# A change to a kernel

A Trainium2 kernel in raw Bass. Each change is traced through the code before it is run; then its result is given, and at the end why.

## The inputs

The reference program's inputs, by name, type and shape:

~~~text
x: float32 [8, 256, 256]
ctx_1024: float32 [8, 256, 256]
L0_attn_Wqkv: float32 [768, 256]
L0_attn_bqkv: float32 [768]
L0_attn_Wo: float32 [256, 256]
L0_attn_bo: float32 [256]
L0_xattn_Wq: float32 [256, 256]
L0_xattn_bq: float32 [256]
L0_xattn_Wk: float32 [256, 256]
L0_xattn_bk: float32 [256]
L0_xattn_Wv: float32 [256, 256]
L0_xattn_bv: float32 [256]
L0_xattn_gamma: float32 [256]
L0_xattn_beta: float32 [256]
L0_ffn_w_router: float32 [256, 8]
L0_ffn_wi: float32 [8, 256, 1024]
L0_ffn_wo: float32 [8, 1024, 256]
~~~

## The kernel

This version passes the check below. Parts that the changes do not touch are left out, as marked.

~~~python
from contextlib import ExitStack
import concourse.bass as bass
from concourse import mybir
F32 = mybir.dt.float32
BF16 = mybir.dt.bfloat16
U32 = mybir.dt.uint32
ALU = mybir.AluOpType
ACT = mybir.ActivationFunctionType
AX = mybir.AxisListType.X
P = 128
B, T, D = 8, 256, 256
H, HD, WIN = 16, 16, 64
C = D // P
HC = H // C
QT = T // P
NT = B * QT
G = H // 4
# ... lines 18 to 20 left out
KR = 6 * HD
MR = 3
KEYS0 = {"s": 192, "c": 256}
JOBS = 3 * G
E, TOPK, CAP, F = 8, 2, 160, 1024
GROUPS = 2
GB = B // GROUPS
GT = NT // GROUPS
# ... lines 29 to 31 left out
NG = E * TOPK * GT
# ... lines 33 to 36 left out
BAD = 4096.0
NEG = -3.0e38
EPS = 1e-5
UNITS = [("s", 0), ("s", 1), ("s", 2), ("s", 3), ("c", 0), ("s", 4), ("c", 1), ("s", 5), ("c", 2), ("s", 6), ("c", 3), ("s", 7),
         ("c", 4), ("c", 5), ("c", 6), ("c", 7)]
UNIT_OF = {u: k for k, u in enumerate(UNITS)}
PAIRS = 4
TOK = 3
X1S = 4
WSLOTS = 4
XES = 5
# ... lines 48 to 54 stand in the diff
    return JOBS * k + (2 if k >= 4 else 0)
def in_order():
    plan = []
    def add(slot, name, k, n=0):
        plan.append((slot, len(plan), name, k, n))
    for k, (layer, b) in enumerate(UNITS):
        n0 = first_slot(k)
# ... lines 62 to 74 stand in the diff
            for at, name in ((-19, "KC"), (-18, "CK"), (-11.5, "XC"), (-10.2, "QC"), (-9.2, "SC"), (10, "VC"),
                             (33.3, "FQ"), (34.4, "R1"), (35.2, "L1"), (36.4, "R2"), (37.2, "L2"), (38, "XS"), (38.5, "XR"), (40, "RT")):
# ... lines 77 to 87 stand in the diff
        add(at, "LD", i)
    for i in range(CLEARS):
        add(44 + 5 * i, "CL", i)
    for n in range(GROUPS):
        end = first_slot(UNIT_OF[("c", (n + 1) * GB - 1)]) + 41
        for at, name in ((0, "GA"), (1, "GP"), (2, "GC"), (3, "GD")):
            add(end + at, name, n)
        for i in range(TOPK * GT):
            add(end + 3.1 + 0.75 * i, "GS", n, i)
    begin = [195, 203, 210]
    while len(begin) < len(PASSES) + 1:
# ... lines 99 to 113 left out
    for c in range(GB):
        add(begin[E] + 4.2 + 0.1 * c, "FL", 0, c)
        for at, name in ((2.6, "FM"), (2.8, "FR"), (4.5, "FF"), (4.6, "FN"), (4.9, "FS")):
            add(begin[E + 1 + c] + at, name, 0, c)
        add(begin[-1] + 1.6 + 0.01 * c, "FL", 1, c)
        for at, name in ((0, "FM"), (0.1, "FR"), (1.3, "FF"), (1.4, "FN"), (1.5, "FS")):
            add(begin[-1] + 2 + c + at, name, 1, c)
    return [seg[2:] for seg in sorted(plan)]
PLAN = in_order()
WORK_SEGS = ("QS", "KS", "VS", "KC", "XC", "QC", "VC", "FQ", "XR", "RT", "MT", "YA", "YB", "Y2", "WO", "GP", "XT", "H0", "H1", "H2", "EY")
WB = 3
# ... lines 125 to 130 left out
def attention_and_experts(nc: bass.Bass, a, out):
    with ExitStack() as ctx:
        def sb(name, shape, dt=F32):
            return ctx.enter_context(nc.sbuf_tensor(name, shape, dt))
        def sem(name):
            return ctx.enter_context(nc.semaphore(name))
        def sems(name, n):
            return [sem(f"{name}{i}") for i in range(n)]
# ... lines 139 to 154 left out
        ws = sb("ws", [P, C, 3 * D])
        woT = sb("woT", [P, C, D])
        wc = {n: sb(f"w{n}_c", [P, C, D]) for n in "qkv"}
        bias = sb("bias", [P, 4 * C])
        rows = sb("rows", [P, 5, D])
        bv = {"s": rows[:, 0, :], "c": rows[:, 1, :]}
        bo, gamma, beta = (rows[:, i, :] for i in (2, 3, 4))
        wr = sb("wr", [P, C, 8])
        xres = sb("xres", [P, NT, ROW])
        xT = sb("xT", [P, TOK, C, T])
        cT = sb("cT", [P, TOK, C, T])
        fq = sb("fq", [P, X1S, C, T])
        fk = sb("fk", [P, C, T])
        resq = sb("resq", [P, C, T])
        res_sk = sb("res_sk", [P, C, T])
        resk = sb("resk", [P, C, T])
        parts = {k: sb(f"parts_{k}", [P, 2, 3, C, T], BF16) for k in "qk"}
        PAIR_U = H * T
        arena = sb("arena", [P, PAIRS * PAIR_U])
        stack = {}
        for i in range(PAIRS):
            for n, side in enumerate("qk"):
                at = i * PAIR_U + n * PAIR_U // 2
                stack[side, i] = arena[:, at:at + PAIR_U // 2].bitcast(BF16).rearrange("p (h t) -> p h t", h=H)
        vone = {layer: sb(f"v_{layer}", [P, 2, QT, H, 32]) for layer in "sc"}
        negm = sb("negm", [P, 2, QT, H])
        rm = sb("rm", [P, QT, H])
        mp = sb("mp", [P, 2, QT, P], BF16)
        mT = sb("mT", [MR * H, 2, T], BF16)
        probs = sb("probs", [P, 2, 4, 384])
        yT = sb("yT", [P, G, T])
        rec = sb("rec", [P, QT, H])
        ynat = {layer: sb(f"ynat_{layer}", [P, QT, D]) for layer in "sc"}
        yn_T = sb("yn_T", [P, C, T])
        x1_T = sb("x1_T", [P, C, T])
        x2_T = sb("x2_T", [P, C, T])
        r = {layer: sb(f"r_{layer}", [P, QT, D]) for layer in "sc"}
        stats = {layer: sb(f"stats_{layer}", [P, QT, 6]) for layer in "sc"}
        mv = {layer: sb(f"mv_{layer}", [P, QT, 2]) for layer in "sc"}
        rstd = {layer: sb(f"rstd_{layer}", [P, QT]) for layer in "sc"}
        lnv = {layer: sb(f"lnv_{layer}", [P, QT]) for layer in "sc"}
        newton = sb("newton", [P, QT])
        eps = sb("eps", [P, 1])
        x1 = sb("x1", [P, X1S, QT, D])
# ... lines 199 to 205 stand in the diff
        top, topi, diff, expd = (ranked[:, i, :, :] for i in range(4))
        topi = topi.bitcast(U32)
        esum = sb("esum", [P, NT])
        gates = sb("gates", [P, NT, TOPK])
        idxf = sb("idxf", [P, NT, TOPK])
        choice = sb("choice", [P, GROUPS, NG], BF16)
        before = sb("before", [P, NG])
        pos = sb("pos", [P, GROUPS, TOPK * GT])
        slot = sb("slot", [P, GROUPS, TOPK * GT])
        late = sb("late", [P, GROUPS, TOPK * GT])
        put = sb("put", [P, GROUPS * TOPK * GT], U32)
# ... lines 217 to 223 left out
        for i in range(WSLOTS):
            at = i * PAIR_U
            wi.append(arena[:, at:at + C * F].rearrange("p (c n) -> p c n", c=C))
            wo.append(arena[:, at + C * F:at + PAIR_U].rearrange("p (c n) -> p c n", c=FC))
        hT = [flat(xT, "s c t")[:, 0:FC * CAP].rearrange("p (f t) -> p f t", f=FC), flat(ws, "c n")[:, 0:FC * CAP].rearrange("p (f t) -> p f t", f=FC)]
        xe = [flat(vone["s"], "s t h d")[:, i * 2 * ROW:(i + 1) * 2 * ROW].rearrange("p (t d) -> p t d", t=2) for i in range(3)]
        xe += [flat(parts["q"], "s n c t").bitcast(F32)[:, i * 2 * ROW:(i + 1) * 2 * ROW].rearrange("p (t d) -> p t d", t=2) for i in range(2)]
        xeT = [flat(tile, "c t")[:, 0:C * CAP].rearrange("p (c t) -> p c t", c=C) for tile in (woT, yn_T)]
        ye = [r["s"], ynat["s"]]
        old_ctx = flat(cT, "s c t")
        last_stats = old_ctx[:, 0:NT * 6].rearrange("p (t s) -> p t s", s=6)
        last_mv = old_ctx[:, NT * 6:NT * 8].rearrange("p (t s) -> p t s", s=2)
        last_rstd, last_log, last_newton, last_shift = (old_ctx[:, NT * i:NT * (i + 1)] for i in (8, 9, 10, 11))
        x_dram = nc.dram_tensor("expert_x", [E * GROUPS * CAP, ROW], F32).ap()
        y_dram = nc.dram_tensor("token_y", [TOKENS + P + P // 4, D], F32).ap()
        ws_in = sems("ws_in", 2); bias_in = sem("bias_in"); w_s_v_in = sem("w_s_v_in"); bv_in = sem("bv_in"); rows_in = sem("rows_in"); w_s_o_in = sem("w_s_o_in")
# ... lines 240 to 246 stand in the diff
        byk_full = sems("byk_full", 2); exp_ready = sem("exp_ready")
        pv_full = sem("pv_full"); yT_ready = sem("yT_ready")
        part0 = {side: sem(f"part0_{side}") for side in "qk"}
        split = {side: sem(f"split_{side}") for side in "qk"}
        stacked = {side: sems(f"stacked_{side}", PAIRS) for side in "qk"}
        v_sum = sem("v_sum"); v_ready = sem("v_ready")
        mp_ready = sem("mp_ready"); m_rows = sems("m_rows", 2)
        xb_ready = sem("xb_ready"); ynat_ready = sem("ynat_ready")
        x1_ready = sem("x1_ready"); x1b_ready = sem("x1b_ready"); x2_ready = sem("x2_ready")
        var_ready = {n: sem(f"var_ready_{n}") for n in ("s", "c", "out")}
        lnv_ready = {n: sem(f"lnv_ready_{n}") for n in ("s", "c", "out")}
        rstd_ready = {n: sem(f"rstd_ready_{n}") for n in ("s", "c", "out")}
        dve_seq = sem("dve_seq"); pool_seq = sem("pool_seq")
        routed = sem("routed"); gates_ready = sem("gates_ready"); diff_ready = sem("diff_ready"); expd_ready = sem("expd_ready")
        choice_ready = sem("choice_ready"); ids_ready = sem("ids_ready")
        x2_stored = sem("x2_stored"); numbered = sem("numbered"); pool_cols = sem("pool_cols"); shift_ready = sem("shift_ready"); targets = sem("targets")
# ... lines 263 to 265 left out
        out_ready = sem("out_ready"); out_stored = sem("out_stored")
        def wait(eng, semaphore, value):
            if value > 0:
                eng.wait_ge(semaphore, value)
# ... lines 270 to 273 left out
        def emptied(eng, name, k):
            b, n = WORK_TURN[name, k]
            eng.wait_ge(work_free[b], n + 1)
# ... lines 277 to 282 left out
                f = handlers.get(name)
                if f is not None:
                    layer, b = UNITS[k]
                    f(k, n, layer, b)
        def x_T(b):
            return xT[:, X_SLOT[b], :, :] if X_SLOT[b] < TOK else cT[:, TOK - 1, :, :]
        block = ctx.enter_context(nc.Block())
        @block.sync
        def _(sp):
            sp.dma_start(ws[:, :, 0:D], a["w_s_qk"][:, :, 0:D]).then_inc(ws_in[0], 16)
            sp.dma_start(xT[:, 0, :, :], a["x_T"][0]).then_inc(x_in[0], 16)
# ... lines 294 to 327 stand in the diff
            def XL(k, n, layer, b):
                wait(sp, xb_ready, b - 1)
                sp.dma_start(xres[:, b * QT:(b + 1) * QT, 0:D], a["x"][b].rearrange("(t p) d -> p t d", p=P)).then_inc(xres_in[b % 2], 16)
            def CL(i, n, layer, b):
                if i == 0:
                    sp.wait_ge(zeros_ready, 1)
                sp.dma_start(x_dram.rearrange("(p n) d -> p (n d)", p=P)[:, i * FILL:(i + 1) * FILL], no_rows).then_inc(cleared, 16)
            def LX(k, n, layer, b):
                computed(sp, "VS", UNIT_OF["s", X_BEFORE[b]])
                sp.dma_start(x_T(b), a["x_T"][b]).then_inc(x_in[X_SLOT[b]], 16)
            def LC(k, n, layer, b):
                if b == 2:
                    computed(sp, "VS", UNIT_OF["s", 3])
                else:
                    computed(sp, "VC", UNIT_OF["c", b - TOK])
                sp.dma_start(cT[:, b % TOK, :, :], a["ctx_T"][b]).then_inc(c_in[b % TOK], 16)
            def stack_side(side, k):
                if k >= PAIRS:
                    last_t(sp, k - PAIRS)
                sp.wait_ge(split[side], k + 1)
                for i, part in enumerate(Q_SLOTS if side == "q" else K_SLOTS):
                    sp.dma_start(stack[side, k % PAIRS][i * HD:(i + 1) * HD, :, :], parts[side][:, k % 2, part, :, :])\
                        .then_inc(stacked[side][k % PAIRS], 16)
            def side_q(k, n, layer, b):
                stack_side("q", k)
# ... lines 353 to 362 stand in the diff
                if x == 0:
                    sp.wait_ge(pv_full, G * UNIT_OF["s", B - 1] + G)
                if x % E == 0:
                    for k in range(TOPK):
                        for half in range(2):
                            sp.wait_ge(put_done[k][half], GT // 2 * 16 * (n + 1))
                if x == 3:
                    for k in (14, 15):
                        sp.wait_ge(stacked["q"][k % PAIRS], SIDE * (k // PAIRS + 1))
                if x >= XES:
# ... lines 373 to 375 left out
                sp.dma_start(xe[x % XES][:, 1, :], x_dram[row + P:row + CAP, :].unsqueeze(0).broadcast_to([P // REST, REST, ROW]))\
# ... lines 377 to 392 left out
            walk({"LD": LD, "XL": XL, "CL": CL, "LX": LX, "LC": LC, "SQ": side_q, "SC": side_q, "SK": side_k, "CK": side_k, "MT": MT, "EL": EL, "XS": XS, "FL": FL, "FS": FS})
            sp.wait_ge(out_stored, 16 * B)
        @block.tensor
        def _(pe):
            def work_job(name, k, emit):
                b, n = WORK_TURN[name, k]
                wait(pe, work_free[b], n)
# ... lines 400 to 404 left out
            def by_feature(bank, w, m0, tokens):
                for m in range(C):
                    for c in range(C):
                        last = nc.tensor.matmul(bank[:, m * T:(m + 1) * T], w[:, c, m0 + m * P:m0 + (m + 1) * P], tokens[:, c, :],
                                                start=(c == 0), stop=(c == C - 1))
                return last
            def by_token(bank, w, n0, tokens):
                for t in range(QT):
                    for c in range(C):
                        last = nc.tensor.matmul(bank[:, t * D:(t + 1) * D], tokens[:, c, t * P:(t + 1) * P], w[:, c, n0:n0 + D],
                                                start=(c == 0), stop=(c == C - 1))
                return last
            def QS(k, n, layer, b):
                if b == 0:
                    pe.wait_ge(ws_in[0], 16)
                pe.wait_ge(x_in[X_SLOT[b]], 16 * X_TURN[b])
                work_job("QS", k, lambda bank: by_feature(bank, ws, 0, x_T(b)))
            def KS(k, n, layer, b):
                if b == 0:
                    pe.wait_ge(ws_in[1], 16)
                work_job("KS", k, lambda bank: by_feature(bank, ws, D, x_T(b)))
            def VS(k, n, layer, b):
                if b == 0:
                    pe.wait_ge(w_s_v_in, 16)
                work_job("VS", k, lambda bank: by_token(bank, ws, 2 * D, x_T(b)))
            def KC(k, n, layer, b):
                if b == 0:
                    pe.wait_ge(wc_in["k"], 16)
                pe.wait_ge(c_in[b % TOK], 16 * (b // TOK + 1))
                work_job("KC", k, lambda bank: by_feature(bank, wc["k"], 0, cT[:, b % TOK, :, :]))
            def VC(k, n, layer, b):
                if b == 0:
                    pe.wait_ge(wc_in["v"], 16)
                work_job("VC", k, lambda bank: by_token(bank, wc["v"], 0, cT[:, b % TOK, :, :]))
# ... lines 439 to 442 left out
            def QC(k, n, layer, b):
                if b == 0:
                    pe.wait_ge(wc_in["q"], 16)
                emptied(pe, "XC", k)
                work_job("QC", k, lambda bank: by_feature(bank, wc["q"], 0, x1_T))
            def bank_scores(bank, mask, heads, w, at, emit_pair):
                mw = mask.shape[2]
                nc.tensor.matmul(bank[:, 0:heads * w].rearrange("p (h t) -> p h t", t=w)[:, :, at:at + mw], identb[:, :],
                                 mask[:, :, :].broadcast_to([P, heads, mw]), start=True, stop=False, skip_group_check=True)
                for i in range(heads):
                    lhsT, rhs = emit_pair(i)
                    last = nc.tensor.matmul(bank[:, i * w:(i + 1) * w], lhsT, rhs, start=False, stop=(i == heads - 1), skip_group_check=True)
                return last
            def N(k, j, layer, b):
                q, ks = stack["q", k % PAIRS], stack["k", k % PAIRS]
                if j == 0:
                    if k == 0:
                        pe.wait_ge(ident_ready, 1)
                        pe.wait_ge(masks_ready, 1)
                    pe.wait_ge(stacked["q"][k % PAIRS], SIDE * (k // PAIRS + 1))
                    pe.wait_ge(stacked["k"][k % PAIRS], SIDE * (k // PAIRS + 1))
                job = JOBS * k + j
                wait(pe, nat_free[job % 2], job // 2)
                g, i = divmod(j, 3)
                bank = nat[job % 2]
                if i == 0:
                    h0 = 4 * g
                    last = bank_scores(bank, mq0[layer], 4, P, 0, lambda h: (q[0:KR, h0 + h, 0:P], ks[0:KR, h0 + h, 0:P]))
                else:
                    h0, w = 4 * g + 2 * (i - 1), KEYS0[layer]
                    last = bank_scores(bank, mq1[layer], 2, w, w - mq1[layer].shape[2],
                                       lambda h: (q[0:KR, h0 + h, P:T], ks[0:KR, h0 + h, T - w:T]))
                last.then_inc(nat_full[job % 2], 1)
            def MT(k, n, layer, b):
                pe.wait_ge(mp_ready, k + 1)
                def emit(bank):
                    o = bank[:, :].bitcast(BF16)
                    for t in range(QT):
                        last = nc.tensor.transpose(o[:, t * P:(t + 1) * P], mp[:, k % 2, t, :], identb[:, :])
                    return last
                work_job("MT", k, emit)
# ... lines 484 to 490 stand in the diff
                wait(pe, exp_ready, job - 1)
                g, i = divmod(j, 3)
                bank = byk[job % 2]
                if i < 2:
                    h0, w = 4 * g + 2 * i, KEYS0[layer]
                    last = bank_scores(bank, mk0[layer], 2, w, 0, lambda h: (ks[0:KR + MR, h0 + h, 0:P], q[0:KR + MR, h0 + h, 0:w]))
                else:
                    h0 = 4 * g
                    last = bank_scores(bank, mk1[layer], 4, P, 0, lambda h: (ks[0:KR + MR, h0 + h, P:T], q[0:KR + MR, h0 + h, P:T]))
                last.then_inc(byk_full[job % 2], 1)
            def PV(k, g, layer, b):
                pe.wait_ge(exp_ready, JOBS * k + 3 * g + 3)
                if g == 0:
                    if layer == "s":
                        emptied(pe, "VS", k)
                    else:
                        pe.wait_ge(v_ready, b + 1)
                if g % 2 == 0:
                    wait(pe, yT_ready, (G * k + g) // 2)
                o = (g % 2) * T
                for kt in range(QT):
                    for j in range(4):
                        cols, src = ((0, KEYS0[layer]), (0, KEYS0[layer])) if kt == 0 else ((P, T), (256, 384))
                        last = nc.tensor.matmul(pv[32 * j:32 * j + 32, o + cols[0]:o + cols[1]], vone[layer][:, b % 2, kt, 4 * g + j, :],
                                                probs[:, g % 2, j, src[0]:src[1]], start=(kt == 0), stop=(kt == QT - 1),
                                                skip_group_check=True)
# ... lines 517 to 529 left out
            def WO(k, n, layer, b):
                if b == 0:
                    pe.wait_ge(w_s_o_in, 16)
                emptied(pe, "Y2", k)
                work_job("WO", k, lambda bank: by_token(bank, woT, 0, yn_T))
# ... lines 535 to 538 left out
            def RT(k, n, layer, b):
                if b == 0:
                    pe.wait_ge(wr_in, 16)
                emptied(pe, "XR", k)
                def emit(bank):
                    for t in range(QT):
                        for c in range(C):
                            last = nc.tensor.matmul(bank[:, t * 8:(t + 1) * 8], x2_T[:, c, t * P:(t + 1) * P], wr[:, c, :],
                                                    start=(c == 0), stop=(c == C - 1))
                    return last
                work_job("RT", k, emit)
            def GP(n, _, layer, b):
                pe.wait_ge(pool_consts, 1)
# ... lines 552 to 558 stand in the diff
                def emit(bank):
                    for c in range(C):
                        for t, rows_of in ((0, P), (1, REST)):
                            mm = nc.tensor.transpose(bank[:, c * CAP + t * P:c * CAP + t * P + rows_of],
                                                     xe[x % XES][0:rows_of, t, c * P:(c + 1) * P], ident[0:rows_of, 0:rows_of])
                    return mm
                work_job("XT", x, emit)
            def hidden(name, features):
                def handle(x, _, layer, b):
                    e, n = PASSES[x]
                    if name == "H0":
                        pe.wait_ge(wi_in[e % WSLOTS], 16 * weight_turn(e, n))
                        emptied(pe, "XT", x)
# ... lines 572 to 579 left out
            def EY(x, _, layer, b):
                e, n = PASSES[x]
                pe.wait_ge(wo_in[e % WSLOTS], 16 * weight_turn(e, n))
                for name in ("H0", "H1", "H2"):
                    emptied(pe, name, x)
                def emit(bank):
                    for f in range(FC):
                        nc.tensor.matmul(bank[:, 0:D], hT[x % 2][:, f, 0:P], wo[e % WSLOTS][:, f, :], start=(f == 0), stop=(f == FC - 1))
                    for f in range(FC):
                        for j in range(4):
                            mm = nc.tensor.matmul(bank[32 * j:32 * j + REST, D:D + ZW], hT[x % 2][:, f, P:CAP],
                                                  wo[e % WSLOTS][:, f, j * ZW:(j + 1) * ZW], start=(f == 0), stop=(f == FC - 1),
                                                  skip_group_check=True)
                    return mm
                work_job("EY", x, emit)
            walk({"QS": QS, "KS": KS, "VS": VS, "KC": KC, "VC": VC, "XC": XC, "QC": QC, "N": N, "MT": MT, "T": T_, "PV": PV,
# ... lines 596 to 598 left out
        def _(act):
# ... lines 600 to 602 left out
            def biased(dst, name, k, first, func):
                bank = computed(act, name, k)
                for m in range(C):
                    last = nc.scalar.activation(dst[:, m, :], bank[:, m * T:(m + 1) * T], func, bias=bias[:, first + m:first + m + 1])
                return last
            def parts_free(side, k):
                if k >= 2:
                    act.wait_ge(stacked[side][(k - 2) % PAIRS], SIDE * ((k - 2) // PAIRS + 1))
            def QS(k, n, layer, b):
# ... lines 612 to 614 left out
                biased(parts["q"][:, k % 2, 0, :, :], "QS", k, 0, ACT.Identity).then_inc(part0["q"], 1)
            def KS(k, n, layer, b):
                parts_free("k", k)
                biased(parts["k"][:, k % 2, 0, :, :], "KS", k, C, ACT.Identity).then_inc(part0["k"], 1)
            def QC(k, n, layer, b):
                if b >= X1S:
                    computed(act, "FQ", UNIT_OF["c", b - X1S])
                elif b == GB - 1:
# ... lines 623 to 626 left out
            def KC(k, n, layer, b):
                parts_free("k", k)
                if b > 0:
                    act.wait_ge(split["k"], UNIT_OF["c", b - 1] + 1)
                biased(parts["k"][:, k % 2, 0, :, :], "KC", k, 3 * C, ACT.Relu).then_inc(part0["k"], 1)
                biased(fk[:, :, :], "KC", k, 3 * C, ACT.Relu).then_inc(released("KC", k), 1)
            def copy_out(name, dst, prior=None):
                def handle(k, n, layer, b):
                    bank = computed(act, name, k)
                    if prior is not None and b > 0:
                        computed(act, prior, UNIT_OF[layer, b - 1])
                    nc.scalar.activation(dst[:, :, :], two(bank), ACT.Copy).then_inc(released(name, k), 1)
# ... lines 639 to 646 stand in the diff
                n0 = KEYS0[layer]
                if i == 0:
                    wait(act, pv_full, G * k + g - 1)
                act.wait_ge(byk_full[job % 2], job // 2 + 1)
                bank = byk[job % 2]
                if i < 2:
                    dst, src = probs[:, g % 2, 2 * i:2 * i + 2, 0:n0], bank[:, 0:2 * n0].rearrange("p (a b) -> p a b", a=2)
                else:
                    dst, src = probs[:, g % 2, :, 256:384], bank[:, :].rearrange("p (a b) -> p a b", a=4)
                nc.scalar.activation(dst, src, ACT.Exp, scale=0.25).then_inc(exp_ready, 1)
            def PV(k, g, layer, b):
# ... lines 658 to 712 left out
                                                scale=last_rstd[:, t:t + 1])
                last.then_inc(out_ready, 1)
            walk({"QS": QS, "KS": KS, "KC": KC, "QC": QC, "XC": copy_out("XC", x1_T), "Y2": copy_out("Y2", yn_T, "WO"),
                  "XR": copy_out("XR", x2_T, "RT"), "MT": MT, "T": T_, "PV": PV, "R1": R1, "R2": R2, "R3": R3, "GC": GC, "WL": WL,
                  "XT": XT, "H0": hidden("H0", range(0, 3)), "H2": hidden("H2", range(6, 8)), "FR": FR, "FN": FN})
        @block.vector
        def _(dve):
            V = nc.vector
            seq = [0]
            def link(ins):
                seq[0] += 1
# ... lines 724 to 729 stand in the diff
                dve.wait_ge(part0[side], k + 1)
                p = [parts[side][:, k % 2, i, :, :] for i in range(3)]
                bank = computed(dve, name, k)
                if b == 0:
                    dve.wait_ge(bias_in, 16)
                for m in range(C):
                    i = V.scalar_tensor_tensor(out=rest[:, m, :], in0=bank[:, m * T:(m + 1) * T], scalar=bias[:, first + m:first + m + 1],
                                               in1=p[0][:, m, :], op0=ALU.add, op1=ALU.subtract)
                i.then_inc(released(name, k), 1)
                emptied(dve, name, k)
                link(V.tensor_copy(p[1], rest[:, :, :]))
                V.tensor_tensor(p[2], rest[:, :, :], p[1], ALU.subtract).then_inc(split[side], 1)
            def SQ(k, n, layer, b):
                split_psum("q", "QS", k, b, 0, resq)
# ... lines 744 to 751 stand in the diff
                wait(dve, split["q"], k)
                p = [parts["q"][:, k % 2, i, :, :] for i in range(3)]
                link(V.tensor_tensor(resq[:, :, :], fq[:, b % X1S, :, :], p[0], ALU.subtract))
                link(V.tensor_copy(p[1], resq[:, :, :]))
                V.tensor_tensor(p[2], resq[:, :, :], p[1], ALU.subtract).then_inc(split["q"], 1)
            def v_out(name, k, layer, b):
                if b == 0:
                    dve.wait_ge(bv_in if layer == "s" else rows_in, 16)
                if b >= 2:
                    dve.wait_ge(pv_full, G * UNIT_OF[layer, b - 2] + G)
                bank = computed(dve, name, k)
                return V.tensor_tensor(vone[layer][:, b % 2, :, :, 0:HD], bank[:, :].rearrange("p (t h d) -> p t h d", t=QT, h=H),
                                       bv[layer].unsqueeze(1).broadcast_to([P, QT, D]).rearrange("p t (h d) -> p t h d", h=H), ALU.add)
            def VS(k, n, layer, b):
                v_out("VS", k, layer, b).then_inc(released("VS", k), 1)
# ... lines 767 to 780 left out
            def MP(k, n, layer, b):
                for i in range(2):
                    dve.wait_ge(nat_free[i], JOBS // 2 * (k + 1))
                if k >= 2:
                    computed(dve, "MT", k - 2)
                m, p = negm[:, k % 2, :, :], [mp[:, k % 2, :, i * H:(i + 1) * H] for i in range(3)]
                link(V.tensor_copy(p[0], m))
                link(V.tensor_tensor(rm[:, :, :], m, p[0], ALU.subtract))
                link(V.tensor_copy(p[1], rm[:, :, :]))
                V.tensor_tensor(p[2], rm[:, :, :], p[1], ALU.subtract).then_inc(mp_ready, 1)
            def moments(layer):
                for t in range(QT):
                    i = V.bn_stats(stats[layer][:, t, :], r[layer][:, t, :])
                link(i)
# ... lines 795 to 797 left out
            def newton_step(y, variance, tmp):
                link(V.tensor_tensor(tmp, y, y, ALU.mult))
                link(V.scalar_tensor_tensor(out=tmp, in0=variance, scalar=EPS, in1=tmp, op0=ALU.add, op1=ALU.mult))
                link(V.tensor_scalar(tmp, tmp, -0.5, 1.5, ALU.mult, ALU.add))
                link(V.tensor_tensor(y, y, tmp, ALU.mult))
# ... lines 803 to 805 left out
            def Y1(name, t):
                def handle(k, n, layer, b):
                    bank = computed(dve, name, k)
                    if layer == "s" and b > 0:
                        computed(dve, "Y2", UNIT_OF["s", b - 1])
                    y = bank[:, :].rearrange("p (h d) -> p h d", h=H)
                    link(V.reciprocal(rec[:, t, :], y[:, :, HD]))
                    i = V.tensor_tensor(ynat[layer][:, t, :].rearrange("p (h d) -> p h d", h=H), y[:, :, 0:HD],
                                        rec[:, t, :].unsqueeze(2).broadcast_to([P, H, HD]), ALU.mult)
                    i.then_inc(released(name, k), 1)
                    if layer == "s" and t == QT - 1:
                        emptied(dve, "YA", k)
                        emptied(dve, "YB", k)
                        V.sem_inc(ynat_ready, 1)
                return handle
            def FQ(k, n, layer, b):
                bank = computed(dve, "FQ", k)
                for name in ("YA", "YB"):
                    emptied(dve, name, k)
# ... lines 825 to 830 left out
                emptied(dve, "FQ", k)
                moments("c")
                if b == 0:
                    dve.wait_ge(rows_in, 16)
# ... lines 835 to 838 left out
                link(i)
            def L1(k, n, layer, b):
# ... lines 841 to 845 left out
                link(i)
# ... lines 847 to 855 left out
            def WO(k, n, layer, b):
# ... lines 857 to 860 left out
                emptied(dve, "WO", k)
# ... lines 862 to 869 left out
            def GA(n, _, layer, b):
                emptied(dve, "RT", UNIT_OF["c", (n + 1) * GB - 1])
# ... lines 872 to 874 left out
                link(i)
                V.tensor_tensor(diff[:, tiles, :], top[:, tiles, :], top[:, tiles, 0:1].broadcast_to([P, GT, 8]), ALU.subtract)\
# ... lines 877 to 879 left out
                link(i)
                link(V.tensor_copy(idxf[:, tiles, :], topi[:, tiles, 0:TOPK]))
                dve.wait_ge(pool_consts, 1)
                by_choice = choice[:, n, :].rearrange("p (e k t) -> p t e k", e=E, k=TOPK)
                for k in range(TOPK):
                    i = V.tensor_tensor(by_choice[:, :, :, k], iota_e[:, :].unsqueeze(1).broadcast_to([P, GT, E]),
                                        idxf[:, tiles, k].unsqueeze(2).broadcast_to([P, GT, E]), ALU.is_equal)
# ... lines 887 to 890 left out
            def GC(n, _, layer, b):
                bank = computed(dve, "GP", n)
                upto, sums = bank[:, 0:NG], bank[:, NG:2 * NG]
                link(V.tensor_tensor_scan(before[:, :], goes_on[:, :], sums, 0.0, ALU.mult, ALU.add))
                link(V.tensor_tensor(before[:, :], before[:, :], sums, ALU.subtract))
                i = V.tensor_tensor(before[:, :], before[:, :], upto, ALU.add)
                i.then_inc(released("GP", n), 1)
                emptied(dve, "GP", n)
                link(V.tensor_tensor(before[:, :], before[:, :], choice[:, n, :], ALU.mult))
                link(V.tensor_reduce(pos[:, n, :], before[:, :].rearrange("p (e kt) -> p kt e", e=E), AX, ALU.add))
                V.tensor_scalar(late[:, n, :], pos[:, n, :], float(CAP), BAD, ALU.is_gt, ALU.mult)
                link(V.tensor_tensor(slot[:, n, :], slot[:, n, :], pos[:, n, :], ALU.add))
                link(V.tensor_tensor(slot[:, n, :], slot[:, n, :], late[:, n, :], ALU.add))
                V.tensor_copy(put[:, n * TOPK * GT:(n + 1) * TOPK * GT], slot[:, n, :]).then_inc(routed, 1)
            def GD(n, _, layer, b):
                tiles = slice(n * GT, (n + 1) * GT)
                dve.wait_ge(expd_ready, n + 1)
                link(V.tensor_reduce(esum[:, tiles], expd[:, tiles, :], AX, ALU.add))
                link(V.reciprocal(esum[:, tiles], esum[:, tiles]))
                V.tensor_tensor(gates[:, tiles, :], expd[:, tiles, 0:TOPK], esum[:, tiles].unsqueeze(2).broadcast_to([P, GT, TOPK]), ALU.mult)\
# ... lines 911 to 917 left out
            def EY(x, _, layer, b):
# ... lines 919 to 922 left out
                if x == 0:
                    dve.wait_ge(pool_cols, 1)
# ... lines 925 to 928 left out
            def FM(n, c, layer, _):
# ... lines 930 to 934 left out
                link(i)
# ... lines 936 to 945 left out
            walk({"LD": LD, "SQ": SQ, "SK": SK, "SC": SC, "VS": VS, "VC": VC, "N": N, "MP": MP, "YA": Y1("YA", 0), "YB": Y1("YB", 1),
                  "FQ": FQ, "L1": L1, "L2": L2, "WO": WO, "L3": L3, "RT": RT, "GA": GA, "GC": GC, "GD": GD,
                  "H1": H1, "EY": EY, "FM": FM, "FF": FF})
        @block.gpsimd
        def _(pool):
            g_ = nc.gpsimd
            seq = [0]
            def link(ins):
                seq[0] += 1
                ins.then_inc(pool_seq, 1)
                pool.wait_ge(pool_seq, seq[0])
# ... lines 957 to 962 stand in the diff
                last = g_.memset(m[:, :, :], 0.0)
            link(last)
            g_.affine_select(out=identb[:, :], in_=identb[:, :], compare_op=ALU.not_equal, fill=1.0, base=0,
                             pattern=[[-1, P]], channel_multiplier=1)
            g_.affine_select(out=ident[:, :], in_=ident[:, :], compare_op=ALU.not_equal, fill=1.0, base=0,
                             pattern=[[-1, P]], channel_multiplier=1).then_inc(ident_ready, 1)
            keep(causal_q, 0, 1, -1)
            keep(window_q, 0, 1, -1)
            keep(window_q1, P - WIN, 1, -1)
            keep(causal_k, 0, -1, 1)
            keep(window_k0, 0, -1, 1)
            link(keep(window_k1, 0, -1, 1))
            keep(window_q, WIN - 1, -1, 1)
            keep(window_q1, -1, -1, 1)
            keep(window_k0, WIN - 1, 1, -1)
            keep(window_k1, WIN - 1, 1, -1).then_inc(masks_ready, 1)
            g_.memset(no_rows, NO_TOKEN).then_inc(zeros_ready, 1)
            for j in range(P // REST):
# ... lines 981 to 988 stand in the diff
            link(g_.iota(iota_e[:, :], [[1, E]], base=0, channel_multiplier=0, allow_small_or_imprecise_dtypes=True))
            link(g_.memset(goes_on[:, :].rearrange("p (a b) -> p a b", b=TOPK * GT)[:, :, 0:1], 0.0))
            g_.affine_select(out=tri[:, :], in_=tri[:, :], compare_op=ALU.is_ge, fill=0.0, base=0,
                             pattern=[[1, P]], channel_multiplier=-1).then_inc(pool_consts, 1)
            link(g_.memset(xres[:, :, D:ROW], 0.0))
            g_.iota(xres[:, :, ID:ID + 1], [[P, NT], [0, 1]], base=0, channel_multiplier=1, allow_small_or_imprecise_dtypes=True)
            g_.iota(xres[:, :, ID4:ID4 + 1], [[4 * P, NT], [0, 1]], base=0, channel_multiplier=4, allow_small_or_imprecise_dtypes=True)\
                .then_inc(numbered, 1)
            def put_gates(tile, tiles, k):
                g_.tensor_copy(xres[:, tile:tile + tiles, GATE], gates[:, tile:tile + tiles, k]).then_inc(ids_ready, 1)
            def CK(k, n, layer, b):
                pool.wait_ge(part0["k"], k + 1)
                emptied(pool, "KC", k)
                wait(pool, split["k"], k)
                p = [parts["k"][:, k % 2, i, :, :] for i in range(3)]
                link(g_.tensor_tensor(resk[:, :, :], fk[:, :, :], p[0], ALU.subtract))
                link(g_.tensor_copy(p[1], resk[:, :, :]))
                g_.tensor_tensor(p[2], resk[:, :, :], p[1], ALU.subtract).then_inc(split["k"], 1)
            def XB(k, n, layer, b):
                pool.wait_ge(xres_in[b % 2], 16 * (b // 2 + 1))
                if b == 0:
                    pool.wait_ge(rows_in, 16)
                x_b = xres[:, b * QT:(b + 1) * QT, 0:D]
                g_.tensor_tensor(x_b, x_b, bo.unsqueeze(1).broadcast_to([P, QT, D]), ALU.add).then_inc(xb_ready, 1)
            def XC(k, n, layer, b):
# ... lines 1014 to 1016 left out
                g_.tensor_tensor(x1_b, x1_b, beta.unsqueeze(1).broadcast_to([P, QT, D]), ALU.add).then_inc(x1b_ready, 1)
            def VC(k, n, layer, b):
                emptied(pool, "VC", k)
                v = vone["c"][:, b % 2, :, :, 0:HD]
                g_.tensor_scalar(v, v, 0.0, None, ALU.max).then_inc(v_ready, 1)
# ... lines 1022 to 1042 left out
            def ES(x, _, layer, b):
                emptied(pool, "EY", x)
# ... lines 1045 to 1054 left out
            walk({"CK": CK, "XB": XB, "XC": XC, "VC": VC, "GS": GS, "ES": ES})
# ... lines 1056 to 1063 left out
def laid_out(i):
    import numpy as np
    w, bqkv = i["L0_attn_Wqkv"].T, i["L0_attn_bqkv"]
    biases = [by_place_in_head(v).reshape(C, P) for v in (bqkv[0:D], bqkv[D:2 * D], i["L0_xattn_bq"], i["L0_xattn_bk"])]
    return {
        "x": i["x"],
        "x_T": np.ascontiguousarray(i["x"].reshape(B, T, C, P).transpose(0, 3, 2, 1)),
        "ctx_T": np.ascontiguousarray(i["ctx_1024"].reshape(B, T, C, P).transpose(0, 3, 2, 1)),
        "w_s_qk": by_partition(np.concatenate([by_place_in_head(w[:, 0:D]), by_place_in_head(w[:, D:2 * D])], axis=1)),
        "w_s_v": by_partition(w[:, 2 * D:3 * D]),
        "w_s_o": by_partition(i["L0_attn_Wo"].T),
        "w_c_q": by_partition(by_place_in_head(i["L0_xattn_Wq"])),
        "w_c_k": by_partition(by_place_in_head(i["L0_xattn_Wk"])),
        "w_c_v": by_partition(i["L0_xattn_Wv"]),
        "bias": np.ascontiguousarray(np.concatenate(biases).T),
        "rows": np.stack([bqkv[2 * D:3 * D], i["L0_xattn_bv"], i["L0_attn_bo"], i["L0_xattn_gamma"], i["L0_xattn_beta"]]),
        "w_router": by_partition(i["L0_ffn_w_router"]),
        "ffn_wi": np.stack([by_partition(w) for w in i["L0_ffn_wi"]]),
        "ffn_wo": np.stack([by_partition(w) for w in i["L0_ffn_wo"]]),
    }
def kernel(**inputs):
# ... lines 1085 to 1092 left out
    out = nc.dram_tensor("out", [B, T, D], F32, kind="ExternalOutput").ap()
# ... lines 1094 to 1096 left out
~~~

## The check

Each version is built for the chip and then run in the instruction-level simulator with its race detector on. The run must end, and the outputs must be finite and agree with the reference within bounds. A version can fail by a data race, a semaphore race, a deadlock, NaN or inf, wrong values, a read of memory that it has not written, or a refusal by the build. The simulator fills memory that was never written with NaN and refuses most reads of bytes that still belong to an earlier tile.

## Change 1, to the kernel above

~~~diff
--- before.py
+++ after.py
@@ -48,7 +48,7 @@
 X_SLOT = (0, 1, 2, 3, 0, 1, 2, 0)
 X_TURN = (1, 1, 1, 1, 2, 2, 2, 3)
 X_BEFORE = {4: 0, 5: 1, 6: 2, 7: 4}
-LOADS = (-10, -9.9, -9.8, -4, 8, 15, 15.1, 19, 19.1, 28, 32, 40, 50)
+LOADS = (13, 15, 15.1, 19, 19.1, 28, 32, 40, 50)
 CLEARS, FILL = 13, 400
 PASSES = [(e, 0) for e in range(E)] + [(e, 1) for e in reversed(range(E))]
 def first_slot(k):
@@ -62,13 +62,15 @@
         if layer == "s":
             for later, earlier in X_BEFORE.items():
                 if earlier == b:
-                    add(n0 + 9.6, "LX", UNIT_OF["s", later])
+                    add(n0 + (13 if b < 2 else 9.6), "LX", UNIT_OF["s", later])
             if b == 3:
                 add(n0 + 9.7, "LC", UNIT_OF["c", 2])
             add(n0 + 9, "XL", k)
-            for at, name in ((-19, "QS"), (-18, "SQ"), (-17.5, "KS"), (-16.5, "SK"), (8.5, "VS"), (20, "XB"),
+            project = (-25, -24.9) if k == 2 else (-19, -17.5)
+            for at, name in ((project[0], "QS"), (-18, "SQ"), (project[1], "KS"), (-16.5, "SK"), (20, "XB"),
                              (34, "Y2"), (35, "WO"), (36, "R3"), (36.8, "L3")):
                 add(n0 + at, name, k)
+            add(11.4 + k / 100 if k < 2 else n0 + 8.5, "VS", k)
         else:
             if b + TOK < B:
                 add(n0 + 11.1, "LC", UNIT_OF["c", b + TOK])
@@ -77,11 +79,11 @@
                 add(n0 + at, name, k)
         for j in range(JOBS):
             add(n0 + j, "N", k, j)
-            add(n0 + 18 + j, "T", k, j)
-        add(n0 + 12, "MP", k)
-        add(n0 + 14, "MT", k)
+            add(11.5 + 0.03 * j if k == 0 else n0 + 18 + j, "T", k, j)
+        add(11.2 if k == 0 else n0 + 12, "MP", k)
+        add(11.3 if k == 0 else n0 + 14, "MT", k)
         for g in range(G):
-            add(n0 + 22.2 + 3 * g, "PV", k, g)
+            add(11.5 + 0.03 * (3 * g + 4.2) if k == 0 else n0 + 22.2 + 3 * g, "PV", k, g)
         add(n0 + 32.6, "YA", k)
         add(n0 + 32.9, "YB", k)
     for i, at in enumerate(LOADS):
@@ -199,7 +201,7 @@
         logits = sb("logits", [P, NT, E])
         iota_e = sb("iota_e", [P, E])
         tri = sb("tri", [P, P], BF16)
-        onesb = sb("onesb", [P, P], BF16)
+        onesb = sb("onesb", [P, 4 * P], BF16)
         goes_on = sb("goes_on", [P, NG])
         gbase = sb("gbase", [P, GROUPS, TOPK * GT])
         ranked = sb("ranked", [P, 4, NT, 8])
@@ -240,7 +242,7 @@
         wc_in = {n: sem(f"w_c_{n}_in") for n in "qkv"}; wr_in = sem("wr_in"); xres_in = sems("xres_in", 2)
         x_in = sems("x_in", TOK + 1); c_in = sems("c_in", TOK)
         cleared = sem("cleared"); zeros_ready = sem("zeros_ready")
-        ident_ready = sem("ident_ready"); masks_ready = sem("masks_ready"); pool_consts = sem("pool_consts"); ones_in = sem("ones_in")
+        ident_ready = sem("ident_ready"); masks_ready = sem("masks_ready"); pool_consts = sem("pool_consts"); ones_in = sem("ones_in"); ones_ready = sem("ones_ready")
         v_ones = sem("v_ones"); eps_ready = sem("eps_ready")
         work_full = sems("work_full", WB); work_free = sems("work_free", WB)
         nat_full = sems("nat_full", 2); nat_free = sems("nat_free", 2)
@@ -294,34 +296,28 @@
             sp.dma_start(bias[:, :], a["bias"]).then_inc(bias_in, 16)
             sp.dma_start(ws[:, :, D:2 * D], a["w_s_qk"][:, :, D:2 * D]).then_inc(ws_in[1], 16)
             sp.dma_start(x_T(1), a["x_T"][1]).then_inc(x_in[1], 16)
+            sp.dma_start(x_T(2), a["x_T"][2]).then_inc(x_in[2], 16)
+            sp.dma_start(ws[:, :, 2 * D:3 * D], a["w_s_v"]).then_inc(w_s_v_in, 16)
+            sp.dma_start(rows[:, 0:1, :], a["rows"][0:1, :].partition_broadcast(P)).then_inc(bv_in, 16)
+            sp.dma_start(x_T(3), a["x_T"][3]).then_inc(x_in[3], 16)
+            sp.wait_ge(ones_ready, 1)
+            for pair in range(PAIRS):
+                sp.dma_start(stack["k", pair][KR:KR + MR, :, :].rearrange("p h t -> p (h t)").rearrange("p (a b) -> p a b", b=4 * P),
+                             onesb[0:MR, :].unsqueeze(1).broadcast_to([MR, H * T // (4 * P), 4 * P])).then_inc(ones_in, 16)
             def LD(i, n, layer, b):
                 if i == 0:
-                    sp.dma_start(ws[:, :, 2 * D:3 * D], a["w_s_v"]).then_inc(w_s_v_in, 16)
+                    sp.dma_start(rows[:, 1:5, :], a["rows"][1:5, :].partition_broadcast(P)).then_inc(rows_in, 16)
                 elif i == 1:
-                    sp.dma_start(rows[:, 0:1, :], a["rows"][0:1, :].partition_broadcast(P)).then_inc(bv_in, 16)
+                    sp.dma_start(woT[:, :, :], a["w_s_o"]).then_inc(w_s_o_in, 16)
                 elif i == 2:
-                    sp.wait_ge(pool_cols, 1)
-                    ones_rows = arena[KR:KR + MR, :].bitcast(BF16).rearrange("p (i n a b) -> p i n a b", i=PAIRS, n=2, b=P)[:, :, 1, :, :]
-                    for pair in range(PAIRS):
-                        sp.dma_start(ones_rows[:, pair, :, :], onesb[0:MR, :].unsqueeze(1).broadcast_to([MR, H * T // P, P]))\
-                            .then_inc(ones_in, 16)
+                    sp.dma_start(wc["k"][:, :, :], a["w_c_k"]).then_inc(wc_in["k"], 16)
                 elif i == 3:
-                    sp.dma_start(x_T(2), a["x_T"][2]).then_inc(x_in[2], 16)
+                    sp.dma_start(cT[:, 0, :, :], a["ctx_T"][0]).then_inc(c_in[0], 16)
                 elif i == 4:
-                    sp.dma_start(x_T(3), a["x_T"][3]).then_inc(x_in[3], 16)
+                    sp.dma_start(wc["q"][:, :, :], a["w_c_q"]).then_inc(wc_in["q"], 16)
                 elif i == 5:
-                    sp.dma_start(rows[:, 1:5, :], a["rows"][1:5, :].partition_broadcast(P)).then_inc(rows_in, 16)
+                    sp.dma_start(cT[:, 1, :, :], a["ctx_T"][1]).then_inc(c_in[1], 16)
                 elif i == 6:
-                    sp.dma_start(woT[:, :, :], a["w_s_o"]).then_inc(w_s_o_in, 16)
-                elif i == 7:
-                    sp.dma_start(wc["k"][:, :, :], a["w_c_k"]).then_inc(wc_in["k"], 16)
-                elif i == 8:
-                    sp.dma_start(cT[:, 0, :, :], a["ctx_T"][0]).then_inc(c_in[0], 16)
-                elif i == 9:
-                    sp.dma_start(wc["q"][:, :, :], a["w_c_q"]).then_inc(wc_in["q"], 16)
-                elif i == 10:
-                    sp.dma_start(cT[:, 1, :, :], a["ctx_T"][1]).then_inc(c_in[1], 16)
-                elif i == 11:
                     sp.dma_start(wc["v"][:, :, :], a["w_c_v"]).then_inc(wc_in["v"], 16)
                 else:
                     sp.dma_start(wr[:, :, :], a["w_router"]).then_inc(wr_in, 16)
@@ -353,10 +349,9 @@
             def side_k(k, n, layer, b):
                 stack_side("k", k)
             def MT(k, n, layer, b):
-                emptied(sp, "MT", k)
-                for i in range(MR):
-                    sp.dma_start(stack["q", k % PAIRS][KR + i:KR + i + 1, :, :], mT[i * H:(i + 1) * H, k % 2, :])\
-                        .then_inc(m_rows[k % 2], 16)
+                if k >= 2:
+                    emptied(sp, "MT", k)
+                    sp.dma_start(stack["q", k % PAIRS][KR:KR + MR, :, :], mT[:, k % 2, :]).then_inc(m_rows[k % 2], 16)
             def EL(x, _, layer, b):
                 e, n = PASSES[x]
                 row = (e * GROUPS + n) * CAP
@@ -484,7 +479,7 @@
             def T_(k, j, layer, b):
                 q, ks = stack["q", k % PAIRS], stack["k", k % PAIRS]
                 if j == 0:
-                    pe.wait_ge(m_rows[k % 2], 16 * MR * (k // 2 + 1))
+                    pe.wait_ge(m_rows[k % 2], 16 * (k // 2 + 1))
                     if k == 0:
                         pe.wait_ge(ones_in, 16 * PAIRS)
                 job = JOBS * k + j
@@ -552,7 +547,7 @@
                 pe.wait_ge(choice_ready, n + 1)
                 def emit(bank):
                     nc.tensor.matmul(bank[:, 0:NG], tri[:, :], choice[:, n, :], start=True, stop=True)
-                    return nc.tensor.matmul(bank[:, NG:2 * NG], onesb[:, :], choice[:, n, :], start=False, stop=True, skip_group_check=True)
+                    return nc.tensor.matmul(bank[:, NG:2 * NG], onesb[:, 0:P], choice[:, n, :], start=False, stop=True, skip_group_check=True)
                 work_job("GP", n, emit)
             def XT(x, _, layer, b):
                 pe.wait_ge(xe_in[x % XES], 32 * (x // XES + 1))
@@ -639,8 +634,11 @@
                 return handle
             def MT(k, n, layer, b):
                 bank = computed(act, "MT", k)
-                wait(act, m_rows[k % 2], 16 * MR * (k // 2))
+                wait(act, m_rows[k % 2], 16 * (k // 2))
                 nc.scalar.activation(mT[:, k % 2, :], bank[0:MR * H, :].bitcast(BF16)[:, 0:T], ACT.Copy).then_inc(released("MT", k), 1)
+                if k < 2:
+                    emptied(act, "MT", k)
+                    nc.scalar.dma_start(stack["q", k][KR:KR + MR, :, :], mT[:, k, :]).then_inc(m_rows[k], 16)
             def T_(k, j, layer, b):
                 job = JOBS * k + j
                 g, i = divmod(j, 3)
@@ -724,6 +722,7 @@
                 ins.then_inc(dve_seq, 1)
                 dve.wait_ge(dve_seq, seq[0])
             V.memset(eps[:, :], EPS).then_inc(eps_ready, 1)
+            link(V.memset(vone["s"][:, :, :, :, :], 1.0))
             V.memset(mp[:, :, :, :], 0.0)
             def split_psum(side, name, k, b, first, rest):
                 wait(dve, split[side], k)
@@ -744,8 +743,8 @@
             def SK(k, n, layer, b):
                 split_psum("k", "KS", k, b, C, res_sk)
             def LD(i, n, layer, b):
-                if i in (0, 3):
-                    link(V.memset(vone["s" if i == 0 else "c"][:, :, :, :, :], 1.0))
+                if i == 0:
+                    link(V.memset(vone["c"][:, :, :, :, :], 1.0))
             def SC(k, n, layer, b):
                 dve.wait_ge(part0["q"], k + 1)
                 emptied(dve, "QC", k)
@@ -957,6 +956,7 @@
             def keep(m, base, cm, step):
                 return g_.affine_select(out=m[:, :, :], in_=m[:, :, :], compare_op=ALU.is_ge, fill=NEG, base=base,
                                         pattern=[[0, 1], [step, m.shape[2]]], channel_multiplier=cm)
+            g_.memset(onesb[:, :], 1.0).then_inc(ones_ready, 1)
             g_.memset(ident[:, :], 0.0)
             g_.memset(identb[:, :], 0.0)
             for m in (causal_q, window_q, window_q1, causal_k, window_k0, window_k1):
@@ -981,8 +981,7 @@
                 link(g_.memset(quarter[j * REST:(j + 1) * REST, :], float(j)))
             link(g_.iota(spare[:, 0:1], [[0, 1]], base=TOKENS, channel_multiplier=1, allow_small_or_imprecise_dtypes=True))
             link(g_.iota(spare[:, 1:2], [[0, 1]], base=4 * (TOKENS + P), channel_multiplier=1, allow_small_or_imprecise_dtypes=True))
-            g_.memset(onesb[:, :], 1.0).then_inc(pool_cols, 1)
-            g_.memset(tri[:, :], 1.0)
+            g_.memset(tri[:, :], 1.0).then_inc(pool_cols, 1)
             g_.memset(goes_on[:, :], 1.0)
             for n in range(GROUPS):
                 g_.memset(gbase[:, n, :], float(n * CAP - 1))
~~~

### Trace

**Step 1. Inventory.**
- `LOADS`: 13 entries become 9, which sets how many `LD` segments exist.
- Plan: `LX` for b<2 moves to n0+13. QS/KS of k=2 move to -25/-24.9. VS of k<2 moves to 11.4+k/100. MP, MT, T and PV of k=0 are compressed into 11.2 to 11.9.
- `onesb`: [P,128] becomes [P,512] bf16. New semaphore `ones_ready`.
- SP preamble: x_T(2), w_s_v, bv, x_T(3) and the ones rows move here. The `LD` branches are renumbered over rows, woT, wc k/q/v, cT0/1 and wr.
- SP `MT`: one DMA instead of three, only for k>=2. ACT issues the DMA for k<2. `m_rows` counts lose the factor MR.
- GP: `onesb[:, 0:P]`.
- DVE: the vone["s"] memset goes to the preamble, vone["c"] to LD 0.
- Pool: the onesb memset comes first, and `pool_cols` moves to the tri memset.

**Step 2. Does the shortened LOADS match the renumbered branches?**
The segments come from `for i, at in enumerate(LOADS)` with `add(at, "LD", i)`. The new tuple is (13, 15, 15.1, 19, 19.1, 28, 32, 40, 50), nine entries, so i runs 0 to 8.
The SP handler gives:
- i=0 at 13: rows
- i=1 at 15: woT
- i=2 at 15.1: wc k
- i=3 at 19: cT0
- i=4 at 19.1: wc q
- i=5 at 28: cT1
- i=6 at 32: wc v
- `else`: i=7 at 40 and i=8 at 50, both `sp.dma_start(wr[:, :, :], a["w_router"]).then_inc(wr_in, 16)`

Before, i ran 0 to 12 with twelve explicit branches, so only i=12 reached `else`. Five branches left the handler and only four entries left the tuple. `wr` is now written by two DMAs, and `wr_in` ends at 32.

**Step 3. What orders those two DMAs and the reader?**
No printed line waits on `wr_in` between slots 40 and 50 on SP. The only printed wait is in `RT`: `if b == 0: pe.wait_ge(wr_in, 16)`, at first_slot(4)+40 = 50+40 = 90. SP waits between the two issues concern other semaphores, and none covers completion of the wr DMA.
The Trainium skill's page "DMA: Bandwidth & Descriptors" states that two DMAs on one queue are not ordered in their writes; only the full completion count orders them. So write 2 to `wr` is unordered with write 1 over the same bytes.
PE's matmuls read `wr[:, c, :]` after a count of 16. Taken alone, that count can come from either DMA or from a mixture. The bytes are equal, so values would stay right, but the two writes still conflict.

**Step 4. Does k=0's compressed attention stall before that?**
N jobs of k=0 sit at 0 to 11. MP at 11.2 needs `nat_free` 6 on each bank, which those jobs supply. MT follows at 11.3, VS0 at 11.4, VS1 at 11.41, and T j at 11.5+0.03j.
Work turns begin QS0 b0, KS0 b1, QS1 b2, KS1 b0, QS2 b1 (slot -1), KS2 b2 (-0.9), MT0 b0, VS0 b1, VS1 b2. QS2 is released by SQ at 24-18=6, and KS2 by SK at 7.5. Both precede VS0 and VS1 on DVE, so there is no cycle.
PV g keeps the 4.2-job offset: PV0 is at 11.626, after T j=4 at 11.62 and before j=6 at 11.68. ACT's j=6 waits `pv_full` 1, which PV0 gives. The order matches the uncompressed pattern 18 against 22.2.

**Step 5. Can the early QS2 overwrite live parts?**
ACT calls `parts_free`, which for k=2 waits `stacked["q"][0]` at SIDE. SP's SQ 0 stands at slot -18, far ahead. The DVE split runs later at slot 6 and waits part0 at 3. The k side is alike. x_in[2] for QS2 is issued in the preamble.

**Step 6. Are the row DMAs to stack q correct?**
Destination [3,16,256] and source [48,256] both hold 12288 elements. Partition i*H+h maps to row i, head h, the order the three slices gave. `stack_side` already sends [128,2,256] into [16,16,256], so the builder accepts equal counts with differing shapes.
For k<2 ACT does `emptied(act, "MT", k)` before its DMA, so the activation's completion is awaited. `m_rows[0]`: k=0 makes 16 and T waits 16; k=2 from SP makes 32 and T waits 32. ACT's MT k=2 waits 16 before overwriting mT slot 0, and SP's DMA follows that release, so the increments are ordered. At k=14 the wait is 16*8=128, matching eight DMAs.

**Step 7. Ones rows.**
Pool's first memset increments `ones_ready`, and SP waits 1, so onesb is written before it is read. Each view is [3,8,512] on both sides, 4096 bf16 per partition. Four DMAs write disjoint pairs, and T k=0 waits 64, the full total. Unlike `wr_in`, no smaller count is waited on.
Rows 96 to 98 of stack k are untouched by the six 16-row side copies, which end at 96.
GP reads columns 0:128. `pool_consts` is raised after linked Pool instructions that follow the memset.

**Step 8. Moved memsets and `pool_cols`.**
vone["s"] is set to 1.0 and linked before VS0 writes its value columns. vone["c"] is linked at slot 13, before VC of k=4 at 60.
`pool_cols` still follows the linked iotas to `spare`.

**Step 9. Token buffers.**
LX for b=0 at 13 follows VS0 at 11.4 and waits for it through `computed`. For b=1 it is at 25, after 11.41. x_T(3) lies in cT[:,2], and LC of b=2 waits VS of unit s3. These reuses are ordered.
onesb grows by 768 bytes per partition; a full total cannot be formed.

**Step 10. Weighing.**
Everything except the load table closes on the printed lines. The surplus ninth entry produces a second, unguarded DMA into `wr`. It conflicts with the earlier DMA's write.
The wait of 16 on `wr_in` is loose, but it is met only at slot 90, after the overlapping writes. The forecast is a data race on `wr`. The remaining doubt is whether the detector orders same-queue DMAs, in which case a semaphore complaint or a pass could follow.

Verdict before the run: it fails with a data race (chance of passing: 14 in 100).

### Result

The version failed with a data race.

~~~text
RaceCondition: Single-core race (core 0)
WRITE(wr) without proper synchronization with prior op WRITE(wr) that updates wr_in to 16, but this WRITE only waited on wr_in >= 0. Both are SDMA packets (numbered per (queue, engine) ring, over the whole run, in the order their producers registered them): prior is packets on HWDGE queue of SP (qSPDynamicHW) engines 0,1,2,3,4,5,6,7,8,9,10,11,12,13,14,15 (#81 on engine 0); current is packets on HWDGE queue of SP (qSPDynamicHW) engines 0,1,2,3,4,5,6,7,8,9,10,11,12,13,14,15 (#105 on engine 0): same ring (engine 0), but no packet from #81 up to (not including) #105 carries DMB or WB, and a bit on [cut]
Prior Instruction I-149 :  SP DMACopy out=[dt.float32@wr_set:[[16, 128], [1, 16]]] in=[dt.float32@in_w_router_set:[[16, 128], [1, 16]]] queue=qSPDynamicHW mode=Copy oob_is_err=True cce_op=AluOpType.bypass single_packet=False ant_dge_precooked=True  update:S[wr_in]+=16
Current Instruction I-183 :  SP DMACopy out=[dt.float32@wr_set:[[16, 128], [1, 16]]] in=[dt.float32@in_w_router_set:[[16, 128], [1, 16]]] queue=qSPDynamicHW mode=Copy oob_is_err=True cce_op=AluOpType.bypass single_packet=False ant_dge_precooked=True  update:S[wr_in]+=16
~~~

## Trying a fix

Steps 2 and 3 found this fault. Prior I-149 is `LD` 7 at slot 40, packet #81; current I-183 is `LD` 8 at slot 50, packet #105. Both reach `else` and write `wr`; I-183 waited only for `wr_in` >= 0. Eight branches need eight entries, so the surplus 50 goes.

~~~diff
--- before.py
+++ after.py
@@ -49,5 +49,5 @@
 X_TURN = (1, 1, 1, 1, 2, 2, 2, 3)
 X_BEFORE = {4: 0, 5: 1, 6: 2, 7: 4}
-LOADS = (13, 15, 15.1, 19, 19.1, 28, 32, 40, 50)
+LOADS = (13, 15, 15.1, 19, 19.1, 28, 32, 40)
 CLEARS, FILL = 13, 400
 PASSES = [(e, 0) for e in range(E)] + [(e, 1) for e in reversed(range(E))]
~~~

With i from 0 to 7, every load is issued once and `wr_in` ends at 16, the count `RT` waits for. The first eight loads keep the slots they had in the failing run, and `wr` at 40 still precedes `RT` at 90. No space changes and no other count moves. The remaining risk is a later fault hidden by this one, in the moved attention work, the `m_rows` transfers or a left-out wait. Chance of passing: 83 in 100.

The patched version passed the check.

The pass confirms that eight entries close the fault, and no second fault showed in the simulator; the patched version was not run on a chip. It cures the fault: `wr` is loaded once, at slot 40, and `wr_in` ends at the 16 that `RT` awaits. No overlap and no part of the change is given up beyond the repeated load.

## Why change 1 failed

The deciding rule is in the message and in the Trainium skill's page "DMA: Bandwidth & Descriptors": a DMA's write is not ordered after an earlier DMA's write, even on one ring, and the order that a kernel author has is a wait for the full completion count before the second DMA is issued. Before the change thirteen entries against twelve named branches ran the `else` line once, so no second write to `wr` existed and no wait was needed.

On a chip the reported pair writes identical data, so that overlap alone changes no value. With two copies in flight on one semaphore, though, a wait for 16 could in general be met by a mixture of increments before the first copy has fully landed. The DMA page records that hazard. Here the copies are issued far ahead of the router matmuls, and PE has by then waited for the full count of later SP copies on `stacked`; not run.

The trace in hindsight. The trace's forecast was right. Steps 2 and 3 decided it, and what they say of the surplus entry and of the two unordered writes holds. Where step 3 says that equal bytes would keep the values right, that is true of the overlap of the two writes.

The bank turns in step 4 rest on left-out lines that build `WORK_TURN`. The `parts_free` call in ACT's `QS` in step 5 is also left out and was inferred from `KS`.

The result settles the doubt in step 10: the checker does not order the writes of copies on the same queue without a wait. The other point named, the loose 16 on `wr_in`, is absent from the patched version, where one copy brings `wr_in` to exactly 16. The pass of that version also supports the conclusions of steps 4 to 9 in the simulator.

To carry over. When a change shortens a table whose length sets how often an if/elif chain with a catch-all `else` runs, count the entries against the named branches plus the one run meant for the `else`. Each entry beyond that repeats the `else` DMA, which races with the earlier copy unless a wait for that copy's completion stands between them.
